# A change to a kernel

A Trainium2 kernel in raw Bass. Each change is traced through the code before it is run; then its result is given, and at the end why.

## The inputs

From the reference program:

~~~python
kernel_name = 'mk_adaln_ffn_d4_seqx_r8_ae2f1e'
~~~

The reference program's inputs, by name, type and shape:

~~~text
x: float32 [128, 32, 512]
cond_128: float32 [128, 128]
fside_S_0: float32 [32]
L0_cond_W0: float32 [128, 128]
L0_cond_b0: float32 [128]
L0_cond_W1: float32 [128, 128]
L0_cond_b1: float32 [128]
L0_cond_W2: float32 [128, 8]
L0_cond_b2: float32 [8]
L0_cond_weight: float32 [8, 32, 32, 1]
L0_cond_bias_k: float32 [8, 32]
L0_ffn_W_base: float32 [512, 512]
L0_ffn_b_base: float32 [512]
L0_ffn_W_gate: float32 [8, 512]
L0_ffn_A: float32 [8, 16, 512]
L0_ffn_B: float32 [8, 512, 16]
L1_cond_weight: float32 [32, 8, 9]
L1_cond_c_weight: float32 [32, 128]
L1_ffn_W_base: float32 [512, 512]
L1_ffn_b_base: float32 [512]
L1_ffn_W_router: float32 [8, 512]
L1_ffn_A_stack: float32 [8, 16, 512]
L1_ffn_B_stack: float32 [8, 512, 16]
L2_cond_W0: float32 [128, 128]
L2_cond_b0: float32 [128]
L2_cond_W1: float32 [128, 128]
L2_cond_b1: float32 [128]
L2_cond_W2: float32 [128, 8]
L2_cond_b2: float32 [8]
L2_cond_weight: float32 [8, 32, 32, 1]
L2_cond_bias_k: float32 [8, 32]
L2_ffn_rmsnorm_weight: float32 [512]
L2_ffn_Wg: float32 [1376, 512]
L2_ffn_Wu: float32 [1376, 512]
L2_ffn_Wd: float32 [512, 1376]
L3_cond_W0: float32 [128, 128]
L3_cond_b0: float32 [128]
L3_cond_W1: float32 [128, 128]
L3_cond_b1: float32 [128]
L3_cond_W2: float32 [128, 8]
L3_cond_b2: float32 [8]
L3_cond_weight: float32 [8, 32, 32, 1]
L3_cond_bias_k: float32 [8, 32]
L3_ffn_base_W: float32 [512, 512]
L3_ffn_base_b: float32 [512]
L3_ffn_router_W: float32 [15, 512]
L3_ffn_router_b: float32 [15]
L3_ffn_A: float32 [8, 16, 512]
L3_ffn_B: float32 [8, 512, 16]
L3_ffn_expert_map: int32 [15]
~~~

## The kernel

This version passes the check below. Parts that the changes do not touch are left out, as marked.

~~~python
import concourse.bass as bass
from concourse import mybir
from contextlib import ExitStack
P = 128
SAMPLES, CH, H = 128, 32, 512
ROWS = SAMPLES * CH
TILES = ROWS // P
SPT = P // CH
KH = H // P
EXPERTS, RANK = 8, 16
ER = EXPERTS * RANK
ROUTED = 15
INNER = 1376
ICH = 344
NCH = INNER // ICH
IK = (INNER + P - 1) // P
ILAST = INNER - (IK - 1) * P
PH = 4
NJ = H // PH
TAPS = 9
MAGIC = 12582912.0
QMAX = 127.0
NLOG = {0: EXPERTS, 1: EXPERTS, 3: ROUTED}
PADLOG = {0: 8, 1: 8, 3: 16}
NW = {l: H + ER + PADLOG[l] for l in (0, 1, 3)}
SCALING = {0: 1.0, 1: 2.0, 3: 2.0}
MLPS = (0, 2, 3)
MLPW = 2 * P + EXPERTS + 2
AGG = CH * CH
FIRST_LOOP, LAST_LOOP = 6, 30
STEPS = TILES + 4
GUK = (2 * INNER + P - 1) // P
GU_LAST = 2 * INNER - (GUK - 1) * P
UNITS = GUK + KH
GROUPS = GUK // 2 + KH
QSETS, QPARTS = 4, 3
WSLOTS = 3
FILLS = {0: {1: 0, 2: 1, 3: 2, 4: 3, 5: 4},
         1: {1: 5, 2: 6, 3: 7, 4: 8, 5: 9, 6: 10, 7: 11},
         2: {1: 12, 2: 13, 3: 14, 4: 15}}
assert GROUPS == 15
def fill(i, place, quantise):
    if isinstance(i.at, int) and place in FILLS.get(i.at, {}):
        quantise(FILLS[i.at][place])
RT, RT3 = 10, 11
class Tile:
    def __init__(self, base, off, known=None):
        self.base, self.off, self.par, self.known = base, off, off % 2, known or {}
        self.at = base + off if isinstance(base, int) else self.value(1, 0)
    def value(self, mult, add):
        key = (mult, mult * self.off + add)
        if key in self.known:
            return self.known[key]
        return self.base * mult + key[1]
    def back(self, n):
        return Tile(self.base, self.off - n, self.known)
    def live(self):
        return not isinstance(self.at, int) or 0 <= self.at < TILES
def after(eng, sem, tile, per=1, step=None):
    if isinstance(tile.at, int):
        assert tile.at < TILES
        if tile.at < 0:
            return
    eng.wait_ge(sem, tile.value(per, per if step is None else step))
def landed(eng, sems, tile):
    if isinstance(tile.at, int) and tile.at < 0:
        return
    eng.wait_ge(sems[tile.par], tile.value(8, 16 - 8 * tile.par))
def after_last(eng, *uses):
    for sem, tile in uses:
        if tile.live():
            return after(eng, sem, tile)
def at(ap, tile, n=1):
    return ap[bass.ds(tile.value(n, 0), n)]
def build(nc, d):
    fp32, bf16, fp32r = mybir.dt.float32, mybir.dt.bfloat16, mybir.dt.float32r
    i32, u32 = mybir.dt.int32, mybir.dt.uint32
    ALU, ACT, AX = mybir.AluOpType, mybir.ActivationFunctionType, mybir.AxisListType
    ctx = ExitStack()
    with ctx:
        def sb(name, shape, dt=fp32):
            return ctx.enter_context(nc.sbuf_tensor(name, shape, dt))
        def sem(name):
            return ctx.enter_context(nc.semaphore(name))
        agg_dram = {l: nc.dram_tensor(f"agg{l}", (TILES, P, CH), fp32, kind="Internal").ap() for l in MLPS}
        aggb_dram = {l: nc.dram_tensor(f"aggb{l}", (TILES, P), fp32, kind="Internal").ap() for l in MLPS}
        scales_dram = nc.dram_tensor("scales", (1, (GUK + KH) * P), fp32, kind="Internal").ap()
# ... lines 88 to 99 left out
        cond_bias = sb("cond_bias", [P, 3, TILES])
        ident = sb("ident", [P, P])
        blocks = sb("blocks", [P, SPT, CH])
        iota_i, iota = sb("iota_i", [P, EXPERTS], i32), sb("iota", [P, EXPERTS])
# ... lines 104 to 164 left out
        def part(width, parts=P):
            taken[0] += width
            return early[0:parts, taken[0] - width:taken[0]]
# ... lines 168 to 178 left out
        aggb_sb = sb("aggb_sb", [P, 3, CH])
        wam, winv, wscale = (sb(n, [P, UNITS]) for n in ("wam", "winv", "wscale"))
        down_am = sb("down_am", [P, KH, QPARTS])
        wscale_t = sb("wscale_t", [UNITS, P])
        bank = {n: ctx.enter_context(nc.psum_tensor(n, [P, H], fp32))
                for n in ("X1", "X2", "X3", "G", "U", "HB", "YA", "YB")}
        ybank = {0: bank["YA"], 1: bank["YB"], 3: bank["YA"]}
        hb = bank["HB"]
        HT = 256
# ... lines 188 to 193 left out
        scales_out, scales_mm, scales_ok = sem("scales_out"), sem("scales_mm"), sem("scales_ok")
# ... lines 195 to 202 left out
        w_hi_ok, w_lo_ok = sem("w_hi_ok"), sem("w_lo_ok")
        q_am, q_all, q_s, q_max, q_mm, q_ev = (sem(n) for n in ("q_am", "q_all", "q_s", "q_max", "q_mm", "q_ev"))
        q_scaled = [sem(n) for n in ("q_scaled_act", "q_scaled_dve")]
        hi_ok, lo_ok, bd_full, bd_hi_ok, bd_lo_ok, cond_mm = (
            {l: sem(f"{n}{l}") for l in MLPS} for n in ("xs_hi", "xs_lo", "bd_full", "bd_hi", "bd_lo", "cond_mm"))
        cf_ok, ct_mm = ({l: sem(f"{n}{l}") for l in (0, 3)} for n in ("cf_ok", "ct_mm"))
        col_ok = {l: sem(f"col_ok{l}") for l in MLPS}
        c_hi_ok, c_lo_ok, hl_mm, y_done, rt, exp_ok, hw_ok, hwt_mm, hwt_hi_ok, hwt_lo_ok, y_mm, xb_ok, x_ok = (
            {l: sem(f"{n}{l}") for l in (0, 1, 3)} for n in (
                "c_hi", "c_lo", "hl_mm", "y_done", "rt", "exp_ok", "hw_ok", "hwt_mm", "hwt_hi", "hwt_lo", "y_mm",
# ... lines 213 to 231 left out
        def parts_of(g):
            slots = qslots[g % QSETS * QPARTS:]
            if g < GUK // 2:
                out = []
                for a in range(2):
                    u = 2 * g + a
                    rows = P if u < GUK - 1 else GU_LAST
                    out.append((slots[a], rows, H, d["wgu"][u * P:u * P + rows, :], u))
                return out
            j = g - GUK // 2
            return [(slots[a], P, min(H, INNER - a * H), d["wd"][j * P:(j + 1) * P, a * H:min((a + 1) * H, INNER)],
                     GUK + j) for a in range(QPARTS)]
        def part_target(g, a):
            _, rows, cols, _, u = parts_of(g)[a]
            if g < GUK // 2:
                return wgu[:, :, u * P:u * P + rows]
            return wd[:, a * KH:a * KH + cols // P, (u - GUK) * P:(u - GUK + 1) * P]
        def scaled_by_act(g):
            return 1 if g < GUK // 2 else 2
        parts_before, act_before, loads = [0], [0], []
        for g in range(GROUPS):
            parts_before.append(parts_before[-1] + len(parts_of(g)))
            act_before.append(act_before[-1] + scaled_by_act(g))
            loads.append(16 * sum(len(parts_of(h)) for h in range(g % QSETS, g + 1, QSETS)))
        QBANKS = ("G", "U", "X3")
        MIXBANKS = (("G", "U"), ("X1", "X2"), ("HB", "X3"))
        def mm3(out, lh, ll, rh, rl, start, stop, **kw):
            nc.tensor.matmul(out, lh, rh, start=start, stop=False, **kw)
            nc.tensor.matmul(out, lh, rl, start=False, stop=False, **kw)
            return nc.tensor.matmul(out, ll, rh, start=False, stop=stop, **kw)
        block = ctx.enter_context(nc.Block())
        @block.sync
        def _(sp):
# ... lines 265 to 273 left out
            def piece(n):
                src, _, _, w = pieces[n]
                if n >= WSLOTS:
                    sp.wait_ge(w_hi_ok, n - WSLOTS + 1)
                    sp.wait_ge(w_lo_ok, n - WSLOTS + 1)
                sp.dma_start(wslot[n % WSLOTS][:, 0:w], src).then_inc(in_w[n % WSLOTS], 16)
# ... lines 280 to 296 left out
            def params(l, t):
                if not t.live():
                    return
                k = MLPS.index(l)
                sp.wait_ge(agg_out[k], 48)
                after(sp, bd_full[l], t.back(2))
                sp.dma_start(aw[l][t.par][:, :], at(agg_dram[l], t).rearrange("t p o -> (t p) o")).then_inc(
                    in_aw[l][t.par], 16)
            def load_next(t):
                if t.live() and not (isinstance(t.at, int) and t.at == 0):
                    after(sp, x_ok[0], t.back(2))
                    sp.dma_start(x0[t.par][:, :], at(d["x"], t, P)).then_inc(in_x0[t.par], 16)
                params(0, t)
                params(2, t.back(2))
                params(3, t.back(4))
            def store(t):
                if not t.live():
                    return
                after(sp, x_ok[3], t)
                sp.dma_start(at(d["out"], t, P), x3[t.par]).then_inc(out_stored[t.par], 16)
            def step(base, off, known=None):
                i = Tile(base, off, known)
                load_next(i.back(-1))
                store(i.back(4))
            def group(g):
                if g < QSETS:
                    for m in range(3):
                        sp.wait_ge(agg_out[m], 48)
                else:
                    sp.wait_ge(q_mm, parts_before[g - QSETS + 1])
                for slot, rows, cols, src, _ in parts_of(g):
                    sp.dma_start(slot[0:rows, 0:cols], src).then_inc(in_q[g % QSETS], 16)
            for m, l in enumerate(MLPS):
                sp.wait_ge(agg_out[m], 48)
                sp.dma_start(bias_rows[:, m, :], aggb_dram[l]).then_inc(in_c2, 16)
            load_next(Tile(0, 0))
            for g in range(QSETS):
                group(g)
            step(0, 0)
            for n in range(piece_end[0], piece_end[0] + WSLOTS):
                piece(n)
            for g in range(QSETS, QSETS + 5):
                group(g)
            for n in range(piece_end[0] + WSLOTS, piece_end[1]):
                piece(n)
            step(0, 1)
            for g in range(QSETS + 5, GROUPS):
                group(g)
            for n in range(piece_end[1], piece_end[3]):
                piece(n)
            sp.wait_ge(scales_ok, 1)
            sp.dma_start(scales_dram.rearrange("a (c p) -> (a c) p", p=P), wscale_t[:, :]).then_inc(scales_out, 16)
            sp.wait_ge(scales_out, 16)
            sp.dma_start(wgu_s[:, :], scales_dram[:, 0:2 * INNER].broadcast_to((P, 2 * INNER))).then_inc(in_scales, 16)
            sp.dma_start(wd_s[:, :], scales_dram[:, GUK * P:].broadcast_to((P, H))).then_inc(in_scales, 16)
            for i in range(2, FIRST_LOOP):
                step(i - i % 2, i % 2)
            with sp.Fori(FIRST_LOOP, LAST_LOOP, 2) as i:
                known = {(1, c): sp.snap(i + c) for c in range(-5, 3)}
                known |= {(P, c * P): sp.snap(i * P + c * P) for c in (-4, -3, 1, 2)}
                step(i, 0, known)
                step(i, 1, known)
            for i in range(LAST_LOOP, STEPS):
                step(i - i % 2, i % 2)
            for b in range(2):
                sp.wait_ge(out_stored[b], 16 * (TILES // 2))
        @block.gpsimd
        def _(pool):
            g = nc.gpsimd
            g.memset(ident[:, :], 0.0).then_inc(pool_const, 1)
            g.memset(blocks[:, :, :], 1.0).then_inc(pool_const, 1)
            g.memset(neg_half[:, :], -0.5).then_inc(iota_ok, 1)
            g.iota(iota_i[:, :], [[1, EXPERTS]], base=0, channel_multiplier=0).then_inc(iota_ok, 1)
            pool.wait_ge(pool_const, 2)
            g.affine_select(out=ident[:, :], in_=ident[:, :], compare_op=ALU.not_equal, fill=1.0, base=0,
                            pattern=[[-1, P]], channel_multiplier=1).then_inc(ident_ok, 1)
            g.affine_select(out=blocks[:, :, :], in_=blocks[:, :, :], compare_op=ALU.is_ge, fill=0.0, base=0,
                            pattern=[[-CH, SPT], [0, CH]], channel_multiplier=1).then_inc(pool_const, 1)
            pool.wait_ge(pool_const, 3)
            g.affine_select(out=blocks[:, :, :], in_=blocks[:, :, :], compare_op=ALU.is_ge, fill=0.0, base=CH - 1,
                            pattern=[[CH, SPT], [0, CH]], channel_multiplier=-1).then_inc(blocks_ok, 1)
            pool.wait_ge(blocks_ok, 1)
            def kernels(l, t):
                if not t.live():
                    return
                landed(pool, in_aw[l], t)
# ... lines 383 to 394 left out
            def built_before(l, t):
                i = t.back(-{0: 0, 2: 2, 3: 4}[l])
                this = [(2, i.back(2)), (3, i.back(4)), (0, i)]
                before = [(2, i.back(3)), (3, i.back(5)), (0, i.back(1))]
                return {0: [], 3: this[2:], 2: this[1:]}[l] + before
            def low(l, t, src, hi, lo):
                if not t.live():
                    return
                after(pool, hi[1], t)
                g.tensor_tensor(lo[0], src, hi[0].bitcast(fp32), ALU.subtract).then_inc(lo[1], 1)
            def x0_low(t):
                if not t.live():
                    return
                landed(pool, in_x0, t)
                low(0, t, x0[t.par][:, :], (xs_hi[0][:, :], hi_ok[0]), (xs_lo[0][:, :], lo_ok[0]))
            def gated(c, t):
                if not t.live():
                    return
                after(pool, silu_ok, t, NCH, c + 1)
                after(pool, u_ok, t, NCH, c + 1)
                if c == 0:
                    after(pool, tq2_mm, t.back(1), 3)
                g.tensor_tensor(hh[:, c * ICH:(c + 1) * ICH], gu[:, c % 2, 1, :], gu[:, c % 2, 0, :],
                                ALU.mult).then_inc(h_ok, 1)
            def add_bias(l, t, x, readers):
                if not t.live():
                    return
                for s in readers:
                    after(pool, s, t)
                g.tensor_tensor(x, x, bias[l][:, :], ALU.add).then_inc(xb_ok[l], 1)
            def step(base, off):
                i = Tile(base, off)
                t1, t2, t3, t4 = (i.back(n) for n in (1, 2, 3, 4))
                gated(3, t3)
                add_bias(0, i, x0[i.par][:, :], (hi_ok[0], lo_ok[0]))
                add_bias(3, t4, x3[t4.par], (hi_ok[3], lo_ok[3]))
                kernels(0, i.back(-1))
                kernels(3, t4.back(-1))
                add_bias(1, t1, x1[t1.par][:, :], (t1_mm,))
                if t2.live():
                    after(pool, st, t2, 6, 1)
                    g.tensor_tensor(rms[:, :], ms[:, :], neg_half[:, :], ALU.pow).then_inc(rms_ok, 1)
                if t3.live():
                    after(pool, x3s_ok, t3)
                    g.tensor_tensor(x3[t3.par], x3[t3.par], x2[t3.par][:, :], ALU.add).then_inc(x3_ok, 1)
                    after(pool, x3_ok, t3)
                    low(3, t3, x3[t3.par], (xs_hi[3][:, :], hi_ok[3]), (xs_lo[3][:, :], lo_ok[3]))
                kernels(2, t2.back(-1))
                x0_low(i.back(-1))
                gated(0, t2)
                gated(1, t2)
                gated(2, t2)
# ... lines 447 to 450 left out
            step(0, 1)
            for i in range(2, FIRST_LOOP):
                step(i - i % 2, i % 2)
            with pool.Fori(FIRST_LOOP, LAST_LOOP, 2) as i:
                step(i, 0)
                step(i, 1)
# ... lines 457 to 459 left out
        def _(act):
            s = nc.scalar
            def split_hi(n):
                _, hi, _, w = pieces[n]
                act.wait_ge(in_w[n % WSLOTS], 16 * (n // WSLOTS + 1))
                s.activation(hi, wslot[n % WSLOTS][:, 0:w], ACT.Copy).then_inc(w_hi_ok, 1)
            act.wait_ge(in_mlp, 32)
            act.wait_ge(net_mm, 3)
            for m in range(3):
                s.activation(h1[:, m * P:(m + 1) * P], bank["X1"][:, m * P:(m + 1) * P], ACT.Gelu,
                             bias=mlp[:, m, MLPW - 2:MLPW - 1]).then_inc(net_act, 1)
            act.wait_ge(net_mm, 6)
# ... lines 472 to 487 left out
            def x0_high(t):
                if not t.live():
                    return
                landed(act, in_x0, t)
                after(act, cond_mm[0], t.back(1))
                s.activation(xs_hi[0][:, :], x0[t.par][:, :], ACT.Copy).then_inc(hi_ok[0], 1)
            def cond_out(l, t):
                if not t.live():
                    return
                after(act, cond_mm[l], t)
                after(act, col_ok[l], t)
                s.activation(c_full[l], bank["X2" if l == 0 else "X3"][:, :], ACT.Identity,
                             bias=bias_col[l][t.par][:, :]).then_inc(cf_ok[l], 1)
            def c_high(l, t):
                if not t.live():
                    return
                after(act, ct_mm[l], t)
                if l == 0:
                    after_last(act, (y_done[1], t.back(2)), (y_done[0], t.back(1)))
                else:
                    after(act, y_done[3], t.back(1))
                s.activation(c_hi[l][:, :, :].rearrange("p a b -> p (a b)"), bank["X2" if l == 0 else "X3"][:, :],
                             ACT.Copy).then_inc(c_hi_ok[l], 1)
            def exps(l, t):
                if not t.live():
                    return
                n = NLOG[l]
                if l == 3:
                    after(act, rt[3], t, RT3, 4)
                    s.activation(ex[3][:, 0:n], ls[3][:, 0:n], ACT.Exp, accum_out=rsum[3][:, :]).then_inc(exp_ok[3], 1)
                else:
                    after(act, rt[l], t, RT, 3)
                    s.activation(ex[l][:, 0:n], ls[l][:, 0:n], ACT.Exp).then_inc(exp_ok[l], 1)
            def hwt_high(l, t):
                if not t.live():
                    return
                after(act, hwt_mm[l], t)
                after(act, y_mm[l], t.back(1))
                s.activation(hwt_hi[l][:, :], hb[:, HT:HT + P], ACT.Copy).then_inc(hwt_hi_ok[l], 1)
            def silu(c, t):
                if not t.live():
                    return
                after(act, g_ok, t, NCH, c + 1)
                v = gu[:, c % 2, 0, :]
                s.activation(v, v, ACT.Silu, scale=s1[t.par][:, :]).then_inc(silu_ok, 1)
            def step(base, off):
                i = Tile(base, off)
                t1, t2, t3, t4 = (i.back(n) for n in (1, 2, 3, 4))
                cond_out(0, i)
                fill(i, 1, quantise)
                hwt_high(1, t2)
                c_high(0, i)
                fill(i, 2, quantise)
                cond_out(3, t4)
                if t3.live():
# ... lines 543 to 550 left out
                exps(0, i)
                fill(i, 3, quantise)
                def product_out(k):
                    after(act, tq2_mm, t3, 3, k + 1)
                    after(act, dn_mm, t3.back(1))
                    src = bank["GUG"[k]]
                    n = 4 if k < 2 else 2
                    out = q2_t[:, 4 * k:4 * k + n, :].rearrange("p a b -> p (a b)")
                    s.activation(out, src[:, 0:n * P], ACT.Identity, bias=-MAGIC).then_inc(q2t_ok, 1)
# ... lines 560 to 577 left out
                hwt_high(0, i)
                fill(i, 4, quantise)
                if t2.live():
                    after(act, cw_ok, t2)
                    after(act, u_mm, t2.back(1), NCH)
                    s.activation(q_t[:, :, :].rearrange("p a b -> p (a b)"), bank["X1"][:, :], ACT.Square,
                                 bias=bias_col[2][t2.par][:, :], accum_out=ss[:, :]).then_inc(sq_ok, 1)
                x0_high(i.back(-1))
                fill(i, 5, quantise)
                exps(3, t4)
                if t3.live():
# ... lines 589 to 591 left out
                if t2.live():
                    after(act, tq_mm, t2)
                    after(act, u_mm, t2.back(1), NCH)
                    s.activation(q_t[:, :, :].rearrange("p a b -> p (a b)"), bank["X1"][:, :], ACT.Identity,
                                 bias=-MAGIC).then_inc(qt_ok, 1)
                silu(0, t2)
                hwt_high(3, t4)
                if t1.live():
                    after(act, t1c_mm, t1)
                    after_last(act, (y_done[0], i), (y_done[1], t1.back(1)))
                    s.activation(c_hi[1][:, :, :].rearrange("p r (s c) -> p s r c", s=SPT),
                                 bank["X1"][:, :].rearrange("p (s r c) -> p s r c", s=SPT, r=PH),
                                 ACT.Copy).then_inc(c_hi_ok[1], 1)
                fill(i, 6, quantise)
                silu(1, t2)
                exps(1, t1)
                fill(i, 7, quantise)
                silu(2, t2)
                silu(3, t2)
            def evacuate(g):
                for a, (_, rows, cols, _, u) in enumerate(parts_of(g)):
                    n = parts_before[g] + a
                    act.wait_ge(q_mm, n + 1)
                    src, dst = bank[QBANKS[n % 3]], part_target(g, a)
                    k, w = dst.shape[1], dst.shape[2]
                    ins = s.activation(dst, src[:, 0:k * P].rearrange("p (k i) -> p k i", k=k)[:, :, 0:w],
                                       ACT.Identity, bias=-MAGIC)
                    if cols % P:
                        ins = s.activation(wd[0:ILAST, IK - 1, (u - GUK) * P:(u - GUK + 1) * P],
                                           src[0:ILAST, k * P:(k + 1) * P], ACT.Identity, bias=-MAGIC)
                    ins.then_inc(q_ev, 1)
            def quantise(g):
                if g < GROUPS:
                    act.wait_ge(q_max, g + 1)
                    for slot, rows, cols, _, u in parts_of(g)[0:scaled_by_act(g)]:
                        s.activation(slot[:, 0:cols], slot[:, 0:cols], ACT.Identity, scale=winv[:, u:u + 1],
                                     bias=MAGIC).then_inc(q_scaled[0], 1)
                if g:
                    evacuate(g - 1)
            x0_high(Tile(0, 0))
            step(0, 0)
            for n in range(piece_end[0], piece_end[1]):
                split_hi(n)
            step(0, 1)
            for n in range(piece_end[1], piece_end[3]):
                split_hi(n)
            for i in range(2, FIRST_LOOP):
                step(i - i % 2, i % 2)
            with act.Fori(FIRST_LOOP, LAST_LOOP, 2) as i:
                step(i, 0)
                step(i, 1)
            for i in range(LAST_LOOP, STEPS):
                step(i - i % 2, i % 2)
        @block.vector
        def _(dve):
            v = nc.vector
            def split_lo(n):
                _, hi, lo, w = pieces[n]
                dve.wait_ge(w_hi_ok, n + 1)
                v.tensor_tensor(lo, wslot[n % WSLOTS][:, 0:w], hi.bitcast(fp32), ALU.subtract).then_inc(w_lo_ok, 1)
            v.memset(wam[:, :], 1.0).then_inc(q_am, 1)
            for x in (xp_hi, xp_lo):
                for j in (0, NJ + 1):
                    v.memset(x[:, :, j:j + 1].bitcast(fp32), 0.0).then_inc(pads_ok, 1)
            dve.wait_ge(iota_ok, 2)
            v.tensor_copy(iota[:, :], iota_i[:, :]).then_inc(member_ok, 1)
            dve.wait_ge(in_map, 16)
            v.tensor_copy(map_f[:, :], map_i[:, :]).then_inc(member_ok, 1)
            dve.wait_ge(member_ok, 2)
# ... lines 661 to 663 left out
            dve.wait_ge(net_mm, 9)
            lgs = bank["X3"][:, 0:3 * EXPERTS].rearrange("p (m e) -> p m e", m=3)
            v.tensor_tensor(att[:, :, :], lgs, b2row[:, :, :], ALU.add).then_inc(att_dve, 1)
            dve.wait_ge(att_dve, 1)
# ... lines 668 to 689 left out
            v.tensor_copy(cond_bias[:, :, :].rearrange("p m t -> p (m t)"),
                          bank["X3"][:, P:P + 3 * TILES]).then_inc(c2_ok, 1)
            def bias_column(l, t):
                if not t.live():
                    return
                after(dve, sq_ok if l == 2 else cf_ok[l], t.back(2))
                v.tensor_copy(bias_col[l][t.par][:, :],
                              cond_bias[:, MLPS.index(l), bass.ds(t.at, 1)]).then_inc(col_ok[l], 1)
            def c_low(l, t):
                if not t.live():
                    return
                after(dve, c_hi_ok[l], t)
                v.tensor_tensor(c_lo[l][:, :, :].rearrange("p a b -> p (a b)"), bank["X2" if l == 0 else "X3"][:, :],
                                c_hi[l][:, :, :].rearrange("p a b -> p (a b)").bitcast(fp32),
                                ALU.subtract).then_inc(c_lo_ok[l], 1)
            def route_hidden(l, t):
                v.tensor_tensor(hw[:, :].rearrange("p (e r) -> p e r", e=EXPERTS),
                                hb[:, 0:ER].rearrange("p (e r) -> p e r", e=EXPERTS),
                                route[l][:, :, None].broadcast_to((P, EXPERTS, RANK)), ALU.mult).then_inc(hw_ok[l], 1)
            def router01_pick(l, t):
# ... lines 710 to 714 left out
                v.max(top[l][:, :], hb[:, ER:ER + n]).then_inc(rt[l], 1)
                after(dve, rt[l], t, RT, 2)
                v.tensor_scalar(ls[l][:, :], lg[l][:, :], top[l][:, 0:1], None, ALU.subtract).then_inc(rt[l], 1)
                v.max_index(top_i[l][:, :], top[l][:, :], lg[l][:, :]).then_inc(rt[l], 1)
                after(dve, rt[l], t, RT, 4)
                v.tensor_copy(top_f[l][:, :], top_i[l][:, :]).then_inc(rt[l], 1)
                after(dve, rt[l], t, RT, 5)
                v.tensor_scalar(kept[l][:, :], iota[:, :], top_f[l][:, 0:1], None, ALU.is_equal).then_inc(rt[l], 1)
                after(dve, rt[l], t, RT, 6)
                v.scalar_tensor_tensor(kept2[l][:, :], iota[:, :], top_f[l][:, 1:2], kept[l][:, :],
                                       ALU.is_equal, ALU.add).then_inc(rt[l], 1)
            def router01_weigh(l, t):
                if not t.live():
                    return
                after(dve, rt[l], t, RT, 7)
                after(dve, exp_ok[l], t)
                v.scalar_tensor_tensor(kept[l][:, :], ex[l][:, :], 1.0, kept2[l][:, :], ALU.mult, ALU.mult,
                                       accum_out=rsum[l][:, :]).then_inc(rt[l], 1)
                after(dve, rt[l], t, RT, 8)
                v.reciprocal(rinv[l][:, :], rsum[l][:, :]).then_inc(rt[l], 1)
                after(dve, rt[l], t, RT, 9)
                v.tensor_scalar(route[l][:, :], kept[l][:, :], rinv[l][:, :], SCALING[l], ALU.mult,
                                ALU.mult).then_inc(rt[l], 1)
                after(dve, rt[l], t, RT, 10)
                route_hidden(l, t)
            def router3(t):
# ... lines 741 to 744 left out
                v.tensor_tensor(lg[l][:, 0:n], hb[:, ER:ER + n], router_b[:, :], ALU.add).then_inc(rt[l], 1)
                after(dve, rt[l], t, RT3, 1)
                v.tensor_reduce(rmax[:, :], lg[l][:, 0:n], axis=AX.X, op=ALU.max).then_inc(rt[l], 1)
                v.max(top[l][:, :], lg[l][:, 0:n]).then_inc(rt[l], 1)
                after(dve, rt[l], t, RT3, 3)
                v.tensor_scalar(ls[l][:, 0:n], lg[l][:, 0:n], rmax[:, :], None, ALU.subtract).then_inc(rt[l], 1)
                v.match_replace(kept[l][:, 0:n], top[l][:, :], lg[l][:, 0:n], -3.0e38).then_inc(rt[l], 1)
                after(dve, rt[l], t, RT3, 5)
                v.tensor_tensor(kept2[l][:, 0:n], kept[l][:, 0:n], lg[l][:, 0:n], ALU.is_lt).then_inc(rt[l], 1)
                after(dve, rt[l], t, RT3, 6)
                after(dve, exp_ok[l], t)
                v.tensor_tensor(kept[l][:, 0:n], kept2[l][:, 0:n], ex[l][:, 0:n], ALU.mult).then_inc(rt[l], 1)
                v.reciprocal(rinv[l][:, :], rsum[l][:, :]).then_inc(rt[l], 1)
                after(dve, rt[l], t, RT3, 7)
                v.tensor_tensor(picked[:, :, :], kept[l][:, None, 0:n].broadcast_to((P, EXPERTS, n)),
                                member[:, :, :], ALU.mult).then_inc(rt[l], 1)
                after(dve, rt[l], t, RT3, 9)
                v.tensor_reduce(top[l][:, :], picked[:, :, :], axis=AX.X, op=ALU.add).then_inc(rt[l], 1)
                after(dve, rt[l], t, RT3, 10)
                v.tensor_scalar(route[l][:, :], top[l][:, :], rinv[l][:, :], SCALING[l], ALU.mult,
                                ALU.mult).then_inc(rt[l], 1)
                after(dve, rt[l], t, RT3, 11)
                route_hidden(l, t)
            def hwt_low(l, t):
                if not t.live():
                    return
                after(dve, hwt_hi_ok[l], t)
                v.tensor_tensor(hwt_lo[l][:, :], hb[:, HT:HT + P], hwt_hi[l][:, :].bitcast(fp32),
                                ALU.subtract).then_inc(hwt_lo_ok[l], 1)
            def residual(l, t, x_in, x_out, free):
                if not t.live():
                    return
                after(dve, y_mm[l], t)
                after(dve, xb_ok[l], t)
                for sm, b in free:
                    after(dve, sm, b)
                v.tensor_tensor(x_out, ybank[l][:, :], x_in, ALU.add).then_inc(x_ok[l], 1)
            def gate_up(c, t):
                if not t.live():
                    return
                if c >= 2:
                    after(dve, h_ok, t, NCH, c - 1)
                else:
                    after(dve, h_ok, t.back(1), NCH, c + 3)
                after(dve, g_mm, t, NCH, c + 1)
                v.tensor_tensor(gu[:, c % 2, 0, :], bank["G"][:, 0:ICH], wgu_s[:, c * ICH:(c + 1) * ICH],
                                ALU.mult).then_inc(g_ok, 1)
                after(dve, u_mm, t, NCH, c + 1)
                v.tensor_tensor(gu[:, c % 2, 1, :], bank["U"][:, 0:ICH],
                                wgu_s[:, INNER + c * ICH:INNER + (c + 1) * ICH], ALU.mult).then_inc(u_ok, 1)
            def largest(c, t):
                if not t.live():
                    return
                after(dve, h_ok, t, NCH, c + 1)
                v.tensor_reduce(am4[:, c:c + 1], hh[:, c * ICH:(c + 1) * ICH], axis=AX.X, op=ALU.max,
                                apply_absolute_value=True).then_inc(am_ok, 1)
            def step(base, off):
# ... lines 802 to 804 left out
                if t3.live():
# ... lines 806 to 814 left out
                    v.tensor_tensor(s2inv[:, :], s2r[:, :], s1[t3.par][:, :], ALU.mult).then_inc(st2, 1)
                fill(i, 1, quantise)
                hwt_low(1, t2)
                c_low(0, i)
                fill(i, 2, quantise)
                residual(1, t2, x1[t2.par][:, :], x2[t2.par][:, :], [(x3_ok, t2.back(2))])
                bias_column(2, t2)
                router01_pick(0, i)
                router01_weigh(0, i)
                fill(i, 3, quantise)
                if t2.live():
                    after(dve, hi_ok[2], t2)
# ... lines 827 to 830 left out
                hwt_low(0, i)
                fill(i, 4, quantise)
                if t2.live():
                    after(dve, cond_mm[2], t2)
                    after(dve, col_ok[2], t2)
                    after(dve, tq_mm, t2.back(1))
                    v.scalar_tensor_tensor(cw[:, :], bank["X1"][:, :], bias_col[2][t2.par][:, :], rmsw[:, :],
                                           ALU.add, ALU.mult).then_inc(cw_ok, 1)
                    after(dve, cw_ok, t2)
# ... lines 840 to 861 left out
                if t3.live():
                    after(dve, dn_mm, t3)
                    landed(dve, out_stored, t3.back(2))
                    v.scalar_tensor_tensor(x3[t3.par], bank["X3"][:, :], s2[t3.par][:, :], wd_s[:, :], ALU.mult,
                                           ALU.mult).then_inc(x3s_ok, 1)
                residual(0, i, x0[i.par][:, :], x1[i.par][:, :], [(x_ok[1], i.back(2))])
                fill(i, 5, quantise)
                router3(t4)
                if t1.live():
                    after(dve, cv_mm, t1)
                    after(dve, t1c_mm, t1.back(1))
                    v.tensor_tensor(cz[:, :].rearrange("p (s j) -> p s j", s=SPT),
                                    bank["X2"][:, :].rearrange("p (s j) -> p s j", s=SPT),
                                    conv_bias[:, bass.ds(t1.at * SPT, SPT)][:, :, None].broadcast_to((P, SPT, NJ)),
                                    ALU.add).then_inc(cz_ok, 1)
                bias_column(0, i.back(-1))
                bias_column(3, t4.back(-1))
                if isinstance(t2.at, int) and t2.at == 0:
                    dve.wait_ge(in_scales, 32)
                gate_up(0, t2)
                hwt_low(3, t4)
                if t1.live():
                    after(dve, c_hi_ok[1], t1)
                    v.tensor_tensor(c_lo[1][:, :, :].rearrange("p r (s c) -> p s r c", s=SPT),
                                    bank["X1"][:, :].rearrange("p (s r c) -> p s r c", s=SPT, r=PH),
                                    c_hi[1][:, :, :].rearrange("p r (s c) -> p s r c", s=SPT).bitcast(fp32),
                                    ALU.subtract).then_inc(c_lo_ok[1], 1)
                fill(i, 6, quantise)
                largest(0, t2)
                gate_up(1, t2)
                residual(3, t4, x3[t4.par], x3[t4.par], [])
                router01_pick(1, t1)
                fill(i, 7, quantise)
                largest(1, t2)
                gate_up(2, t2)
                router01_weigh(1, t1)
                largest(2, t2)
                gate_up(3, t2)
            def quantise(g):
                if g == GROUPS:
                    dve.wait_ge(scales_mm, 1)
                    v.tensor_copy(wscale_t[:, :], bank["X3"][0:UNITS, 0:P]).then_inc(scales_ok, 1)
                    return
                parts = parts_of(g)
                down = g >= GUK // 2
                dve.wait_ge(in_q[g % QSETS], loads[g])
                dve.wait_ge(q_am, 1)
                for a, (slot, rows, cols, _, u) in enumerate(parts):
                    am_out = down_am[:, u - GUK, a:a + 1] if down else wam[0:rows, u:u + 1]
                    v.tensor_reduce(am_out, slot[0:rows, 0:cols], axis=AX.X, op=ALU.max,
                                    apply_absolute_value=True).then_inc(q_am, 1)
                dve.wait_ge(q_am, 1 + parts_before[g + 1])
                u, n = parts[0][4], 1 if down else 2
                if down:
                    v.tensor_reduce(wam[:, u:u + 1], down_am[:, u - GUK, :], axis=AX.X, op=ALU.max).then_inc(q_all, 1)
                    dve.wait_ge(q_all, u - GUK + 1)
                v.tensor_scalar(wscale[:, u:u + n], wam[:, u:u + n], 1.0 / QMAX, 1e-8, ALU.mult,
                                ALU.max).then_inc(q_s, 1)
                dve.wait_ge(q_s, g + 1)
                v.reciprocal(winv[:, u:u + n], wscale[:, u:u + n]).then_inc(q_max, 1)
                dve.wait_ge(q_max, g + 1)
                for slot, rows, cols, _, u in parts[scaled_by_act(g):]:
                    x = slot[0:rows, 0:cols]
                    v.tensor_scalar(x, x, winv[0:rows, u:u + 1], MAGIC, ALU.mult, ALU.add).then_inc(q_scaled[1], 1)
            dve.wait_ge(c2_ok, 1)
            bias_column(0, Tile(0, 0))
            step(0, 0)
            for n in range(piece_end[0], piece_end[1]):
                split_lo(n)
            step(0, 1)
            for n in range(piece_end[1], piece_end[3]):
                split_lo(n)
            for i in range(2, FIRST_LOOP):
                step(i - i % 2, i % 2)
            with dve.Fori(FIRST_LOOP, LAST_LOOP, 2) as i:
                step(i, 0)
                step(i, 1)
# ... lines 939 to 941 left out
        def _(pe):
            mm = nc.tensor.matmul
            tr = nc.tensor.transpose
            pe.wait_ge(in_mlp, 32)
            pe.wait_ge(in_cond, 16)
            for m in range(3):
                mm(bank["X1"][:, m * P:(m + 1) * P], mlp[:, m, 0:P], cond_t[:, :], start=True,
                   stop=True).then_inc(net_mm, 1)
            pe.wait_ge(in_ctx, 32)
# ... lines 951 to 955 left out
            for m in range(3):
                pe.wait_ge(net_act, m + 4)
                mm(bank["X3"][:, m * EXPERTS:(m + 1) * EXPERTS], h2[:, m * P:(m + 1) * P],
                   mlp[:, m, 2 * P:2 * P + EXPERTS], start=True, stop=True).then_inc(net_mm, 1)
            pe.wait_ge(ident_ok, 1)
            for m in range(3):
                pe.wait_ge(att_dve, 7 + m)
                tr(bank["HB"][0:8, m * P:(m + 1) * P], att[:, m, :], ident[:, :]).then_inc(net_mm, 1)
            pe.wait_ge(in_mix, 16 * 7)
            for m in range(3):
# ... lines 966 to 974 left out
            for m in range(3):
                last = tr(bank["X3"][:, P + m * TILES:P + (m + 1) * TILES], bias_rows[:, m, :],
                          ident[0:TILES, 0:TILES])
            last.then_inc(c2_mm, 1)
            pe.wait_ge(c2_ok, 1)
            def split_done(n):
                pe.wait_ge(w_hi_ok, n)
                pe.wait_ge(w_lo_ok, n)
            def cond(l, t, b, free):
                if not t.live():
                    return
                for s in (hi_ok[l], lo_ok[l], bd_hi_ok[l], bd_lo_ok[l]):
                    after(pe, s, t)
                after_last(pe, *free)
                mm3(bank[b][:, :], bd_hi[l][:, :], bd_lo[l][:, :], xs_hi[l][:, :], xs_lo[l][:, :], True,
                    True).then_inc(cond_mm[l], 1)
            def turn_cond(l, t, b):
                if not t.live():
                    return
                after(pe, cf_ok[l], t)
                for k in range(KH):
                    last = tr(bank[b][:, k * P:(k + 1) * P], c_full[l][:, k * P:(k + 1) * P], ident[:, :])
                last.then_inc(ct_mm[l], 1)
            def hidden_logits(l, t, free):
                if not t.live():
                    return
                after(pe, c_hi_ok[l], t)
                after(pe, c_lo_ok[l], t)
                after_last(pe, *free)
                for k in range(KH):
                    last = mm3(hb[:, 0:NW[l] - H], c_hi[l][:, k, :], c_lo[l][:, k, :], w_hi[l][:, k, H:],
                               w_lo[l][:, k, H:], k == 0, k == KH - 1)
                last.then_inc(hl_mm[l], 1)
            def base(l, t, free, ks=range(KH)):
                if not t.live():
                    return
                if ks[0] == 0:
                    after_last(pe, *free)
                for k in ks:
                    last = mm3(ybank[l][:, :], c_hi[l][:, k, :], c_lo[l][:, k, :], w_hi[l][:, k, 0:H],
                               w_lo[l][:, k, 0:H], k == 0, False)
                if ks[-1] == KH - 1:
                    last.then_inc(y_done[l], 1)
            def hidden_t(l, t):
                if not t.live():
                    return
                after(pe, hw_ok[l], t)
                tr(hb[:, HT:HT + P], hw[:, :], ident[:, :]).then_inc(hwt_mm[l], 1)
            def lora(l, t):
                if not t.live():
                    return
                after(pe, hwt_hi_ok[l], t)
                after(pe, hwt_lo_ok[l], t)
                mm3(ybank[l][:, :], hwt_hi[l][:, :], hwt_lo[l][:, :], b_hi[l][:, :], b_lo[l][:, :], False,
                    True).then_inc(y_mm[l], 1)
            def turn_product(t, k):
                if not t.live():
                    return
                after(pe, r2_ok, t, 3, k + 1)
                dst = bank["GUG"[k]]
                if k == 2:
                    after(pe, q2t_ok, t, 4, 1)
                for c in range(4 * k, min(4 * k + 4, IK)):
                    w = P if c < IK - 1 else ILAST
                    last = tr(dst[0:w, (c % 4) * P:(c % 4 + 1) * P], hh[:, c * P:c * P + w], ident[:, :])
                last.then_inc(tq2_mm, 1)
            def gate_up(c, t):
                if not t.live():
                    return
                after(pe, qt_ok, t)
                for w, b, ok, done in ((0, "G", g_ok, g_mm), (1, "U", u_ok, u_mm)):
                    if c:
                        after(pe, ok, t, NCH, c)
                    else:
                        after(pe, q2t_ok, t.back(1), 4)
                    for k in range(KH):
                        at = w * INNER + c * ICH
                        last = mm(bank[b][:, 0:ICH], q_t[:, k, :], wgu[:, k, at:at + ICH], start=(k == 0),
                                  stop=(k == KH - 1))
                    last.then_inc(done, 1)
            def step(base_, off):
                i = Tile(base_, off)
                t1, t2, t3, t4 = (i.back(n) for n in (1, 2, 3, 4))
                front, rear = range(0, KH // 2), range(KH // 2, KH)
                cond(0, i, "X2", [(cz_ok, t2), (c_lo_ok[0], i.back(1))])
                fill(i, 1, quantise)
                base(1, t2, [], rear)
                hidden_t(1, t2)
                turn_cond(0, i, "X2")
                fill(i, 2, quantise)
                cond(3, t4, "X3", [(x3s_ok, t4)])
                lora(1, t2)
                turn_cond(3, t4, "X3")
                hidden_logits(0, i, [(hwt_lo_ok[1], t2), (hwt_lo_ok[0], i.back(1))])
                fill(i, 3, quantise)
                turn_product(t3, 0)
                turn_product(t3, 1)
                if t1.live():
                    after(pe, x_ok[0], t1)
                    after_last(pe, (c_lo_ok[0], i), (cz_ok, t2))
                    rows = x1[t1.par][:, :].rearrange("p (j q) -> p q j", q=PH)
                    for q in range(PH):
                        last = tr(bank["X2"][:, q * P:(q + 1) * P], rows[:, q, :], ident[:, :])
                    last.then_inc(t1_mm, 1)
                base(0, i, [(x_ok[3], i.back(5)), (x_ok[0], i.back(1))])
                turn_product(t3, 2)
                if t1.live():
                    after(pe, xt_ok, t1)
                    for s in range(SPT):
                        last = tr(bank["X2"][:, s * NJ:(s + 1) * NJ],
                                  xt[:, s, :, :].rearrange("p q c -> p (q c)"), ident[:, :])
                    last.then_inc(t1b_mm, 1)
                hidden_t(0, i)
                fill(i, 4, quantise)
                cond(2, t2, "X1", [(c_lo_ok[1], t2)])
                if t3.live():
                    after(pe, q2t_ok, t3, 4)
                    after_last(pe, (c_lo_ok[3], t4), (x3s_ok, t3.back(1)))
                    for c in range(IK):
                        w = P if c < IK - 1 else ILAST
                        last = mm(bank["X3"][:, :], q2_t[0:w, c, :], wd[0:w, c, :], start=(c == 0),
                                  stop=(c == IK - 1))
                    last.then_inc(dn_mm, 1)
                lora(0, i)
                fill(i, 5, quantise)
                hidden_logits(3, t4, [(hwt_lo_ok[0], i), (hwt_lo_ok[1], t2), (hwt_lo_ok[3], t4.back(1))])
                if t1.live():
                    after(pe, xp_hi_ok, t1)
                    after(pe, xp_lo_ok, t1)
                    out = bank["X2"][:, :].rearrange("p (s j) -> p s j", s=SPT)
                    for n in range(3):
                        last = mm3(out, conv_hi[:, n, :], conv_lo[:, n, :], xp_hi[:, :, n:n + NJ],
                                   xp_lo[:, :, n:n + NJ], n == 0, n == 2)
                    last.then_inc(cv_mm, 1)
                if t2.live():
                    after(pe, rq, t2)
                    for k in range(KH):
                        last = tr(bank["X1"][:, k * P:(k + 1) * P], cw[:, k * P:(k + 1) * P], ident[:, :])
                    last.then_inc(tq_mm, 1)
                base(3, t4, [(x_ok[0], i), (x_ok[3], t4.back(1))], front)
                gate_up(0, t2)
                hidden_t(3, t4)
                if t1.live():
                    after(pe, cz_ok, t1)
                    after_last(pe, (qt_ok, t2), (c_lo_ok[1], t2))
                    for s in range(SPT):
                        last = tr(bank["X1"][:, s * P:(s + 1) * P], cz[:, s * NJ:(s + 1) * NJ], ident[:, :])
                    last.then_inc(t1c_mm, 1)
                fill(i, 6, quantise)
                base(3, t4, [], rear)
                gate_up(1, t2)
                lora(3, t4)
                hidden_logits(1, t1, [(hwt_lo_ok[3], t4), (hwt_lo_ok[0], i), (hwt_lo_ok[1], t2)])
                fill(i, 7, quantise)
                gate_up(2, t2)
                base(1, t1, [(x_ok[1], t2)], front)
                gate_up(3, t2)
            def quantise(g):
                if g == GROUPS:
                    pe.wait_ge(q_ev, parts_before[GROUPS])
                    pe.wait_ge(q_max, GROUPS)
                    tr(bank["X3"][0:UNITS, 0:P], wscale[:, :], ident[:, :]).then_inc(scales_mm, 1)
                    return
                for a, (slot, rows, cols, _, _) in enumerate(parts_of(g)):
                    by_act = a < scaled_by_act(g)
                    if by_act:
                        pe.wait_ge(q_scaled[0], act_before[g] + a + 1)
                    else:
                        pe.wait_ge(q_scaled[1], g + 1)
                    n = parts_before[g] + a
                    if n >= 3:
                        pe.wait_ge(q_ev, n - 2)
                    for k in range(0, cols, P):
                        w = min(P, cols - k)
                        last = tr(bank[QBANKS[n % 3]][0:w, k:k + rows], slot[0:rows, k:k + w], ident[0:rows, 0:rows])
                    last.then_inc(q_mm, 1)
            split_done(piece_end[0])
            pe.wait_ge(ctx_ok, 1)
            step(0, 0)
            split_done(piece_end[1])
            pe.wait_ge(pads_ok, 4)
            step(0, 1)
            for i in range(2, 4):
                step(0 + i - i % 2, i % 2)
            split_done(piece_end[3])
            for i in range(4, FIRST_LOOP):
                step(i - i % 2, i % 2)
            with pe.Fori(FIRST_LOOP, LAST_LOOP, 2) as i:
                step(i, 0)
                step(i, 1)
            for i in range(LAST_LOOP, STEPS):
                step(i - i % 2, i % 2)
def kernel(**inputs):
    import numpy as np
    import concourse.bacc as bacc
    from concourse import mybir as mb
    from concourse.bass_utils import run_bass_kernel_spmd as run
    a = {k: np.asarray(v) for k, v in inputs.items()}
    c = np.ascontiguousarray
    def chunks(m):
        return m.reshape(KH, P, -1).transpose(1, 0, 2)
    w0 = np.concatenate([a["L0_ffn_W_base"], a["L0_ffn_A"].reshape(ER, H), a["L0_ffn_W_gate"]]).T
    w1 = np.concatenate([a["L1_ffn_W_base"], a["L1_ffn_A_stack"].reshape(ER, H), a["L1_ffn_W_router"]]).T
    w3 = np.concatenate([a["L3_ffn_base_W"], a["L3_ffn_A"].reshape(ER, H), a["L3_ffn_router_W"],
                         np.zeros((1, H), np.float32)]).T
    conv = np.zeros((3, PH, CH, PH, CH), np.float32)
    w = a["L1_cond_weight"]
# ... lines 1182 to 1195 left out
    arrays = {
# ... lines 1197 to 1201 left out
        "ctx_w": np.tile(a["L1_cond_c_weight"].T, (1, PH)),
        "ctx_b": np.tile(a["fside_S_0"], PH)[:, None],
# ... lines 1204 to 1221 left out
    for name, v in arrays.items():
        v = c(v)
        sent[f"in_{name}"] = v
        dram[name] = nc.dram_tensor(f"in_{name}", v.shape, mb.dt.from_np(v.dtype), kind="ExternalInput").ap()
    dram["out"] = nc.dram_tensor("out_0", (ROWS, H), mb.dt.float32, kind="ExternalOutput").ap()
# ... lines 1227 to 1230 left out
~~~

## The check

Each version is built for the chip and then run in the instruction-level simulator with its race detector on. The run must end, and the outputs must be finite and agree with the reference within bounds. A version can fail by a data race, a semaphore race, a deadlock, NaN or inf, wrong values, a read of memory that it has not written, or a refusal by the build. The simulator fills memory that was never written with NaN and refuses most reads of bytes that still belong to an earlier tile. The race detector takes semaphore waits and drains, with what follows from them, as order. Queue order serves between TensorE's matmuls and transposes, except in the row-tile case below; on another engine it does not order a compute instruction's write after an earlier compute instruction's read, whatever the distance. It also counts as data races, when nothing orders them, two engines on one PSUM bank and 32-partition quadrant, reads included; two matmuls from different row tiles of one tiling mode into one bank and quadrant; and two Pool instructions in which different Q7 cores both read or both write the same 16 partitions, the cores being counted from each operand's start partition. A wait on an engine's compute instruction covers its earlier compute instructions. Most reads of SBUF or PSUM bytes last written under another tensor's name are refused, padding included.

## Change 1, to the kernel above

~~~diff
--- before.py
+++ after.py
@@ -35,14 +35,13 @@
 GROUPS = GUK // 2 + KH
 QSETS, QPARTS = 4, 3
 WSLOTS = 3
-FILLS = {0: {1: 0, 2: 1, 3: 2, 4: 3, 5: 4},
-         1: {1: 5, 2: 6, 3: 7, 4: 8, 5: 9, 6: 10, 7: 11},
-         2: {1: 12, 2: 13, 3: 14, 4: 15}}
+FILLS = {0: 5, 1: 7, 2: 5}
+FIRST_FILL = {0: 0, 1: 5, 2: 12}
 assert GROUPS == 15
+RT, RT3 = 10, 11
 def fill(i, place, quantise):
-    if isinstance(i.at, int) and place in FILLS.get(i.at, {}):
-        quantise(FILLS[i.at][place])
-RT, RT3 = 10, 11
+    if isinstance(i.at, int) and place <= FILLS.get(i.at, 0):
+        quantise(FIRST_FILL[i.at] + place - 1)
 class Tile:
     def __init__(self, base, off, known=None):
         self.base, self.off, self.par, self.known = base, off, off % 2, known or {}
@@ -620,14 +619,17 @@
                         ins = s.activation(wd[0:ILAST, IK - 1, (u - GUK) * P:(u - GUK + 1) * P],
                                            src[0:ILAST, k * P:(k + 1) * P], ACT.Identity, bias=-MAGIC)
                     ins.then_inc(q_ev, 1)
-            def quantise(g):
-                if g < GROUPS:
+            def quantise(n):
+                if n >= 3:
+                    evacuate(n - 3)
+                if n == GROUPS + 1:
+                    evacuate(n - 2)
+                g = n - 1
+                if 0 <= g < GROUPS:
                     act.wait_ge(q_max, g + 1)
                     for slot, rows, cols, _, u in parts_of(g)[0:scaled_by_act(g)]:
                         s.activation(slot[:, 0:cols], slot[:, 0:cols], ACT.Identity, scale=winv[:, u:u + 1],
                                      bias=MAGIC).then_inc(q_scaled[0], 1)
-                if g:
-                    evacuate(g - 1)
             x0_high(Tile(0, 0))
             step(0, 0)
             for n in range(piece_end[0], piece_end[1]):
@@ -900,7 +902,8 @@
             def quantise(g):
                 if g == GROUPS:
                     dve.wait_ge(scales_mm, 1)
-                    v.tensor_copy(wscale_t[:, :], bank["X3"][0:UNITS, 0:P]).then_inc(scales_ok, 1)
+                    v.tensor_copy(wscale_t[:, :], bank["X1"][0:UNITS, 0:P]).then_inc(scales_ok, 1)
+                if g >= GROUPS:
                     return
                 parts = parts_of(g)
                 down = g >= GUK // 2
@@ -1112,6 +1115,8 @@
                         last = tr(bank["X1"][:, k * P:(k + 1) * P], cw[:, k * P:(k + 1) * P], ident[:, :])
                     last.then_inc(tq_mm, 1)
                 base(3, t4, [(x_ok[0], i), (x_ok[3], t4.back(1))], front)
+                if isinstance(t2.at, int) and t2.at == 0:
+                    pe.wait_ge(q_ev, parts_before[GROUPS])
                 gate_up(0, t2)
                 hidden_t(3, t4)
                 if t1.live():
@@ -1131,9 +1136,11 @@
                 gate_up(3, t2)
             def quantise(g):
                 if g == GROUPS:
-                    pe.wait_ge(q_ev, parts_before[GROUPS])
                     pe.wait_ge(q_max, GROUPS)
-                    tr(bank["X3"][0:UNITS, 0:P], wscale[:, :], ident[:, :]).then_inc(scales_mm, 1)
+                    pe.wait_ge(c_lo_ok[1], 1)
+                    tr(bank["X1"][0:UNITS, 0:P], wscale[:, :], ident[:, :]).then_inc(scales_mm, 1)
+                g -= 2
+                if g < 0:
                     return
                 for a, (slot, rows, cols, _, _) in enumerate(parts_of(g)):
                     by_act = a < scaled_by_act(g)
@@ -1148,6 +1155,8 @@
                         w = min(P, cols - k)
                         last = tr(bank[QBANKS[n % 3]][0:w, k:k + rows], slot[0:rows, k:k + w], ident[0:rows, 0:rows])
                     last.then_inc(q_mm, 1)
+                if g == GROUPS - 2:
+                    pe.wait_ge(scales_ok, 1)
             split_done(piece_end[0])
             pe.wait_ge(ctx_ok, 1)
             step(0, 0)
~~~

### Trace

1. The hunks in order.
   - `FILLS`, `FIRST_FILL`, `fill`: place numbering becomes n = 0..4 on tile 0, 5..11 on tile 1, 12..16 on tile 2. Tile 2 gains place 5. `RT, RT3` only move.
   - ACT `quantise(n)`: evacuates group n-3 (also 14 at n = 16), then scales group n-1. Touches `q_scaled[0]`, `q_ev`, banks G, U, X3.
   - DVE `quantise`: the copy to `wscale_t` reads X1, and n = 16 returns.
   - PE `step`: `q_ev` wait before `gate_up(0, t2)` on tile 2.
   - PE `quantise`: scales transpose goes to X1 after `c_lo_ok[1]`; groups shift to n-2.
   - PE: wait on `scales_ok` after group 13.
   - The SP program is untouched.

2. Numbering. `place <= FILLS.get(i.at, 0)` is false for other tiles, since place is at least 1. Loop tiles have a non-integer `at`. DVE handles groups 0..14 at n = 0..14, ACT scales 0..14 at n = 1..15, PE transposes 0..14 at n = 2..16. ACT evacuates 0..12 at n = 3..15, then 13 and 14 at n = 16. Every group is handled once by each engine.

3. Part counts. GUK = (2752 + 127) // 128 = 22, so groups 0..10 have two parts (22) and groups 11..14 have three (12), 34 in all. `parts_before[5]` = 10, `parts_before[10]` = 20, `parts_before[11]` = 22, `parts_before[13]` = 28.

4. Does the X1 scales transpose collide? At n = 15 (tile 2, place 4) PE waits `q_max` 15, met by DVE at n = 14, and `c_lo_ok[1]` 1. That low part follows the ACT read of X1 through `c_hi_ok[1]`, so both readers of tile 0's X1 have finished. DVE copies after `scales_mm`. PE waits `scales_ok` before `cond(2, t2, "X1", ...)` overwrites the bank. `[0:22, 0:128]` is an fp32 transpose of `wscale` into PSUM, read by VectorE, legal for both. The bytes read are the ones just written, so X1 closes.

5. Do the shifted bank handovers stay ordered? Part n waits `q_ev` n-2, which is the evacuation of part n-3, the previous user of `QBANKS[n % 3]`. Group 14's parts 31, 32, 33 use U, X3, G. The new wait for `q_ev` 34 precedes the first `gate_up`. No bank conflict shows here.

6. Can ACT and PE meet at the same n? PE's two-part group g at n = g+2 has second part 2g+1 and needs `q_ev` 2g-1, the first part of group g-1. ACT evacuates group g-1 at n = (g-1)+3 = g+2, the same fill. ACT therefore has to reach fill n before PE can finish fill n. Within one tile this held for `q_scaled` as well; across a tile boundary the code between tiles matters.

7. Across the boundary from tile 1 to tile 2. After `step(0, 1)` ACT runs `for n in range(piece_end[1], piece_end[3]): split_hi(n)`, each with `act.wait_ge(in_w[n % WSLOTS], ...)`, before tile 2. DVE runs the matching `split_lo`. PE has no such stop there: `split_done(piece_end[3])` comes after tile 3.

8. Who loads those pieces? SP runs `for g in range(QSETS + 5, GROUPS): group(g)` for groups 9..14, and only then `for n in range(piece_end[1], piece_end[3]): piece(n)`. Each `group(g)` starts with `sp.wait_ge(q_mm, parts_before[g - QSETS + 1])`. For g = 14 that is `q_mm` >= `parts_before[11]` = 22, all of group 10.

9. When does `q_mm` reach 22? Group 10 is now PE's n = 12, tile 2 place 1. Part 20 needs `q_ev` 18, which ACT gives at n = 11 (group 8, tile 1 place 7). Part 21 needs `q_ev` 19, the first part of group 9. ACT's `evacuate(9)` is at n = 12, on tile 2 place 1, after the `split_hi` loop of step 7. So `q_mm` stops at 21 at most.

10. The cycle: SP waits for `q_mm` 22 before issuing the pieces; ACT waits for a piece before reaching tile 2; PE waits for ACT's `q_ev` 19 before `q_mm` 22. Can another program issue the pieces? The printed loader is SP's `piece(n)`. Is the range empty? The piece table is left out, but ACT and DVE split it, PE requires `split_done(piece_end[3])` before tile 4, and layer 3 uses `w_hi[3]` and `w_lo[3]`, so it has work in it. Before the change group 10 was transposed at n = 10 on tile 1, and ACT's evacuation of group 9 sat at that same place, so group 14's load was released in tile 1.

11. The same question at the tile 0 to tile 1 boundary. Group 7's load needs `q_mm` >= `parts_before[4]` = 8, group 3, now PE's n = 5 on tile 1 place 1. PE passes `split_done(piece_end[1])` first, and SP issues the pieces from `piece_end[0] + WSLOTS` to `piece_end[1]` only after groups 4..8. If the layer 1 range has more than three pieces, SP is stuck at group 7 already, with PE and ACT waiting for pieces. The count is on a left-out line, but the separate second loop suggests it does. Either way the jam of step 10 remains.

12. The new tile 2 place 5. ACT's evacuations of 13 and 14 at n = 16 wait for PE's groups at n = 15 and 16, and PE's group 14 waits `q_ev` 31 from ACT's `evacuate(13)`, which precedes `evacuate(14)`. ACT gets to place 5 through `cw_ok`, which needs only PE's `cond(2, ...)` after place 4. That place alone would run.

13. Weighing. The X1 move and the bank reuse close by `scales_ok`, `c_lo_ok[1]` and the added `q_ev` wait. The two-fill delay of `q_mm` was not matched in SP's issue order, which puts weight pieces behind loads that now depend on the next tile's fills. The cycle involves only semaphore thresholds and program order, so it is met on every schedule, probably at the first boundary and otherwise at the second. The forecast is a deadlock.

Verdict before the run: it deadlocks (chance of passing: 4 in 100).

### Result

The version deadlocked.

~~~text
DeadlockException: Deadlock detected!
simulate(): machine quiescent with 11 timeline(s) still parked — deadlock:
  Core 0: SP waits for PE, PE waits for ACT, ACT waits for SP.
  The program has branches, so an instruction said to be still to come may never run.
  Core 0: SP is stuck at I-142 (DMACopy, kernel.py:327): q_mm (Sem154) is 6 and must be >= 8. PE I-4133 (Matmult, kernel.py:1156) would add 1, but comes 11 instructions after I-4121, where PE is stuck; 27 more instructions would add to it.
  Core 0: PE is stuck at I-4121 (EventSemaphore, just after kernel.py:1156): w_hi_ok (Sem148) is 8 and must be >= 11. ACT I-1073 (Activation, kernel.py:464) would add 1, but ACT is stuck at it; 7 more instructions would add to it.
  Core 0: ACT is stuck at I-1073 (Activation, kernel.py:464): in_w2 (Sem109) is 32 and must be >= 48. SP I-149 (DMACopy, kernel.py:278) would add 16, but comes 5 instructions after I-142, where SP is stuck; 2 more instructions would add to it.
  Core 0: PL is stuck at I-427 (EventSemaphore, just before kernel.
~~~

## Trying a fix

Step 11 found it: SP I-142 is group 7's load (`q_mm` 6, needs 8), PE I-4121 is `split_done(piece_end[1])` (`w_hi_ok` 8, needs 11), and ACT I-1073 awaits piece 8 (`in_w2` 32, needs 48). Step 10's cycle at group 14 needs the same reordering. The message is cut.

~~~diff
--- before.py
+++ after.py
@@ -335,13 +335,14 @@
             for n in range(piece_end[0], piece_end[0] + WSLOTS):
                 piece(n)
-            for g in range(QSETS, QSETS + 5):
+            for g in range(QSETS, QSETS + 3):
                 group(g)
             for n in range(piece_end[0] + WSLOTS, piece_end[1]):
                 piece(n)
             step(0, 1)
-            for g in range(QSETS + 5, GROUPS):
+            for g in range(QSETS + 3, GROUPS - 1):
                 group(g)
             for n in range(piece_end[1], piece_end[3]):
                 piece(n)
+            group(GROUPS - 1)
             sp.wait_ge(scales_ok, 1)
             sp.dma_start(scales_dram.rearrange("a (c p) -> (a c) p", p=P), wscale_t[:, :]).then_inc(scales_out, 16)
~~~

Groups 4 to 6 need `q_mm` at most 6, reached in tile 0, and groups 7 to 13 at most 20, reached in tile 1. The pieces for each boundary are therefore issued before any load that waits on the tile beyond it; only group 14 follows the last pieces. The engines then meet at matching fills. The remaining risk is a quantisation slot that shares bytes, on a left-out line, with a tile 2 buffer. A pass is likely. Chance of passing: 80 in 100.

The patched version failed with a data race.

~~~text
RaceCondition: Single-core race (core 0)
WRITE(wgu_s) without proper synchronization with prior op READ(wgu_s) which is PE instruction #304, but this WRITE is only synchronized with PE instructions through #295. The current op is SDMA packets on HWDGE queue of SP (qSPDynamicHW) engines 0,1,2,3,4,5,6,7,8,9,10,11,12,13,14,15 (#88 on engine 0).
Prior Instruction I-4430 :  PE Matmult wait:S[q_ev]>=28 out=[dt.float32@G_set:[[512, 128], [1, 128]]] in=[dt.float32@ident_set:[[128, 128], [1, 128]], dt.float32@wgu_s_set:[[2752, 128], [1, 128]]] start_tensor_calc=True stop_tensor_calc=True is_transpose=True tile_size=(128, 128) tile_position=(0, 0) 
[cut]
~~~

### A second try, on top of the first

The first deadlock is gone; a race that it hid now shows. SP's DMA writes `wgu_s` with nothing ordering it after PE matmult #304, which reads it as a slot. Its wait `q_ev` >= 28 and bank G fit part 30, group 13's last (30 - 2 = 28, 30 % 3 = 0). The old scales transpose waited for all 34 evacuations. Change 1 removed that wait, and `scales_ok` can now come before group 13's transposes, with group 14 a place later. The message is cut. A repair needs `q_mm` at 34 before either broadcast. Placed before SP's tile 2 step, it would deadlock: ACT's `x0_high(i.back(-1))` needs tile 3's load before the place 5 evacuation of group 13, which group 14's transposes need. The tile 2 step therefore goes first.

~~~diff
--- before.py
+++ after.py
@@ -348,7 +348,9 @@
             sp.dma_start(scales_dram.rearrange("a (c p) -> (a c) p", p=P), wscale_t[:, :]).then_inc(scales_out, 16)
             sp.wait_ge(scales_out, 16)
+            step(2, 0)
+            sp.wait_ge(q_mm, parts_before[GROUPS])
             sp.dma_start(wgu_s[:, :], scales_dram[:, 0:2 * INNER].broadcast_to((P, 2 * INNER))).then_inc(in_scales, 16)
             sp.dma_start(wd_s[:, :], scales_dram[:, GUK * P:].broadcast_to((P, H))).then_inc(in_scales, 16)
-            for i in range(2, FIRST_LOOP):
+            for i in range(3, FIRST_LOOP):
                 step(i - i % 2, i % 2)
             with sp.Fori(FIRST_LOOP, LAST_LOOP, 2) as i:
~~~

`q_mm` 34 comes after every slot transpose, and through PE's waits after the scaling of each slot. Tile 3's input load now precedes that wait, and its own waits concern tile 1. DVE needs `in_scales` only before `gate_up(0, t2)`, after place 5, so no cycle appears. The risk is another slot alias on a left-out line, such as a tile 2 buffer written before place 5. The first race shown was on `wgu_s`, which makes a pass more likely than not. Chance of passing: 80 in 100.

The patched version passed the check.

The passing run confirms the new load order and the scale guard together; it was not run on a chip. No run tests group 14's place or the moved step alone. The patch cures both faults. "`q_mm` at 34 before either broadcast" is too strong: the race names `wgu_s` and a read by group 13 alone. Whether group 14's slots, or any slots at all, share storage with `wgu_s` or `wd_s` respectively rests on left-out lines. SP could wait for `q_ev` 34 at the same line. The overlap of the broadcasts with group 14 goes.

## Why change 1 failed

The deciding rule is the code's own: program order and thresholds. Before the change, tile 0 reached `q_mm` 10, exactly what group 8 needed. The Trainium skill's page on debugging hangs names unsatisfiable semaphore waits as a cause, so a chip would hang too.

The second rule is that a DMA's write into bytes shared with another engine's reads needs a wait, or an explicit drain with what follows from it, that covers their last reader; the scales transpose's own wait formerly gave SP's broadcast that order.

The trace in hindsight. Step 11 decided it: the layer 1 pieces from `piece_end[0] + WSLOTS` on lie behind the load of group 7. Its open doubt, "more than three pieces", rested on the left-out piece table; the message settles it, with piece 8 next, `piece_end[0]` 5 and `piece_end[1]` 11, so six. The jam of steps 7 to 10 was not run alone; the patched version removes it by placing group 14 after the pieces.

Step 4's `[0:22, 0:128]` is miscounted: `UNITS` is `GUK + KH` = 26, so the transpose writes `[0:26, 0:128]`; its conclusion about X1 stands. Step 12 is false in one clause: `cw_ok` "needs only PE's `cond(2, ...)`". DVE also waits `col_ok[2]`, and place 5 on ACT also follows `x0_high` of tile 3.

The trace did not ask what the early `scales_ok` no longer guarantees. The race report shows that slot storage is shared with `wgu_s`, although the layout is left out.

To carry over. When a change moves a pipeline stage to later places, recompute every other engine's threshold on that stage's semaphore. Check too what each waiting queue issues behind the wait, above all at boundaries where another engine needs those later items. When a wait is moved or removed, list what later writes relied on it for order.
